# A change to a kernel

A Trainium2 kernel in raw Bass. Each change is traced through the code before it is run; then its result is given, and at the end why.

## The inputs

From the reference program:

~~~python
kernel_name = 'mk_adj_resnorm_d2_adj_128_08a8eb'
_drawn_inputs = setup_inputs
def setup_inputs(seed: int = 0):
    np.random.seed(seed)
    _w = jnp.asarray
    def _rec_inputs():
        import jax
        import jax.numpy as jnp
        _gk = jax.random.key(seed)
        x = -0.000929 + 1 * jax.random.normal(jax.random.fold_in(_gk, 1), (2708, 128), jnp.float32)
        _w = (1.0 + jnp.arange(2708, dtype=jnp.float32)) ** -0.5
        _w = _w / _w.mean()
        _pij = jnp.clip(0.00590842 * _w[:, None] * _w[None, :], 0.0, 1.0)
        _a = jax.random.uniform(jax.random.fold_in(_gk, 2), (2708, 2708)) < _pij
        _af = _a.astype(jnp.float32)
        adj = _af
        return x, adj
    x, adj = _rec_inputs()
    def _L0_gnn_setup():
        import jax, jax.numpy as jnp
        import numpy as np
        N, D = (8192, 128)
        EDGE_PROB = 0.005
        COS_EPS = 1e-08
        key = jax.random.key(seed)
        kx, ka = jax.random.split(key)
        x = jax.random.normal(kx, (N, D), dtype=jnp.float32)
        adj = (jax.random.uniform(ka, (N, N)) < EDGE_PROB).astype(jnp.float32)
        return {'t': jnp.float32(0.0), 'x': x, 'adj': adj, 'alpha': jnp.float32(0.5), 'beta': jnp.float32(1.0)}
    _L0_gnn_all = _L0_gnn_setup()
    _L0_gnn_in = {k: v for k, v in _L0_gnn_all.items() if k in ('t', 'alpha', 'beta', )}
    del _L0_gnn_all
    def _L1_gnn_setup():
        import jax, jax.numpy as jnp
        import numpy as np
        N_NODE = 4096
        N_FEA_IN = 128
        N_FEA_OUT = 128
        key = jax.random.key(seed)
        k_x, k_a, k_w, k_att = jax.random.split(key, 4)
        stdv_w = 1.0 / np.sqrt(N_FEA_OUT)
        stdv_a = 1.0 / np.sqrt(2 * N_FEA_OUT)
        X = jax.random.normal(k_x, (N_NODE, N_FEA_IN), dtype=jnp.float32)
        A = jax.random.uniform(k_a, (N_NODE, N_NODE), dtype=jnp.float32)
        W = jax.random.uniform(k_w, (N_FEA_IN, N_FEA_OUT), minval=-stdv_w, maxval=stdv_w, dtype=jnp.float32)
        a = jax.random.uniform(k_att, (1, 2 * N_FEA_OUT), minval=-stdv_a, maxval=stdv_a, dtype=jnp.float32)
        return {'X': X, 'A': A, 'W': W, 'a': a}
    _L1_gnn_all = _L1_gnn_setup()
    _L1_gnn_in = {k: v for k, v in _L1_gnn_all.items() if k in ('W', 'a', )}
    del _L1_gnn_all
    return {
        "x": x,
        "adj": adj,
        "L0_gnn_t": _L0_gnn_in["t"],
        "L0_gnn_alpha": _L0_gnn_in["alpha"],
        "L0_gnn_beta": _L0_gnn_in["beta"],
        "L1_gnn_W": _L1_gnn_in["W"],
        "L1_gnn_a": _L1_gnn_in["a"],
    }
def setup_inputs(seed=0):
    import zlib
    import numpy as np
    out = dict(_drawn_inputs(seed))
    spreads = {}
    factors = {}
    for name, (base, spread) in spreads.items():
        noise = np.random.default_rng([zlib.crc32(name.encode()), seed]).standard_normal(out[name].shape)
        drawn = base * np.exp(spread * noise) if base else spread * noise
        out[name] = jnp.asarray(drawn.astype(out[name].dtype))
    for name, factor in factors.items():
        out[name] = (out[name] * factor).astype(out[name].dtype)
    return out
~~~

## The kernel

This version passes the check below. Parts that the changes do not touch are left out, as marked.

~~~python
from contextlib import ExitStack
import concourse.bass as bass
from concourse import mybir
P = 128
N = 2708
T = 22
NP = T * P
D = 128
LAST = N - (T - 1) * P
CH = [(c * 452, min(452, N - c * 452)) for c in range(6)]
NC = len(CH)
GRP = [(g * 4, min(4, T - g * 4)) for g in range(6)]
PAIR = [(2 * g, 2) for g in range(T // 2)]
SL = [(0, 6), (6, 6), (12, 6), (18, 4)]
UNITS = [(jt, c) for jt in range(T) for c in range(NC)]
NU = len(UNITS)
XS = 1024.0
SLOPE = 0.01
R1N = 11264
DEG = 456
EARLY = 11
HB = 5
RW = 452
LN_EXP_SET = 6
WN = 2
DS = WN + 1
EMPTY = -2.0 ** 30
MAGIC = 1.5 * 2.0 ** 23
NV5 = 5
TINY = 2.0 ** -64
EMAX = 80.0
NB = 4 * T
LOROWS = 96
BETA_PLAIN = 16.0
LN_EPS = 1e-5
COS_EPS = 1e-8
ALU = mybir.AluOpType
ACT = mybir.ActivationFunctionType
AX = mybir.AxisListType
# ... lines 40 to 45 left out
class Waiting:
    def __init__(self, eng):
        self.eng = eng
        self.met = {}
    def wait_ge(self, sem, value):
        if value > self.met.get(id(sem), 0):
            self.met[id(sem)] = value
            self.eng.wait_ge(sem, value)
    def covered(self):
        return dict(self.met)
    def only(self, met):
        self.met = dict(met)
class Chain:
    def __init__(self, sem):
        self.sem = sem
        self.n = 0
    def step(self, ins):
        self.n += 1
        ins.then_inc(self.sem, 1)
        return self.n
def rows_of(t):
    return P if t < T - 1 else LAST
def adj_resnorm2_kernel(nc, x, adjT, alpha, beta, W, a, rowk, out):
    with ExitStack() as ctx:
        def sb(name, shape, dt=F32):
            return ctx.enter_context(nc.sbuf_tensor(name, shape, dt))
        def sem(name):
            return ctx.enter_context(nc.semaphore(name))
        AT = sb("AT", [P, T, NP], FP8)
        AW = sb("AW", [P, 3, WN, N], FP8)
        FR = sb("FR", [P, 4256])
        EM = sb("EM", [P, T * D // 2])
        R1 = sb("R1", [P, R1N])
        X = sb("X", [P, NP])
        AO = sb("AO", [P, NP])
        XN = sb("XN", [P, NP])
        Wt = sb("Wt", [P, D])
        ident = sb("ident", [P, P])
        ac = sb("ac", [P, 2])[:, :]
        sm = sb("sm", [P, 22])
        st = sb("st", [P, 13, T])
        flag = sb("flag", [1, 1], I32)
        ln = sb("ln", [P, 24])
        ring = sb("ring", [P, 6, RW])
        TL = sb("TL", [P, 2 * RW])
        hb = ring[:, 0:HB, 0:D]
        U = sb("U", [P, P], BF16)
        ones = sb("ones", [P, 1], BF16)
        both = sb("both", [P, P])[:, :]
        iota = sb("iota", [P, P], BF16)
        idx = sb("idx", [P, 4, T], U32)
        kc = sb("kc", [P, 5 + T])
        tab_part, is_u, e_cap, slot0, no_node = (kc[:, q:q + 1] for q in range(5))
        own_tile = kc[:, 5:5 + T]
        win = sb("win", [1, 2 * T + 1], I32)
        RF = ring[:, :, :].rearrange("p s w -> p (s w)")
# ... lines 102 to 108 left out
        PSALL = ctx.enter_context(nc.psum_tensor("PSALL", [P, 8, 512], F32))
# ... lines 110 to 114 left out
        AOT = R1[:, NP:2 * NP]
        ES = R1[:, 2 * NP:3 * NP]
# ... lines 117 to 121 left out
        XWs = X3
# ... lines 123 to 132 left out
        Rw = FR[:, 3378:3378 + WN * T].rearrange("p (q t) -> p q t", q=WN)
        r01w = FR[:, 3422:3422 + WN * T].rearrange("p (q t) -> p q t", q=WN)
# ... lines 135 to 153 left out
        NDEN = T + 2 * DS
        den_f = R1[:, DEN0:DEN0 + T * P]
        den_f3 = den_f.rearrange("p (t j) -> p t j", t=T)
        den_w = R1[:, DEN0:DEN0 + NDEN * P].rearrange("p (t j) -> p t j", t=NDEN)
        den_h = R1[:, DEN0:DEN0 + NDEN * P].bitcast(BF16).rearrange("p (t j c) -> p t j c", t=NDEN, c=2)
        RB1 = DEN0 + NDEN * P
        erb = R1[:, RB1:RB1 + N]
        emptied = EM[:, :].bitcast(BF16)
        sums = [FR[0:NB, q * RW:(q + 1) * RW] for q in range(3)]
        tab = R1[:, RB1 + N:RB1 + N + N // 2].bitcast(BF16)
        rest = RB1 + N + N // 2
        cb3 = cb.rearrange("p (t j) -> p t j", t=T)
        pairs = [RF[:, 0:2 * RW], RF[:, 2 * RW:4 * RW], FR[:, 1408:1408 + 2 * RW], RF[:, 4 * RW:6 * RW]]
        NZ = 4
        tL = [R1[:, rest:rest + 2 * RW], TL[:, :]]
        XWh = X[:, :].bitcast(BF16).rearrange("p (t d c) -> p t d c", t=T, c=2)
        YT = R1[:, 0:NP]
        xpY = R1[:, 2 * NP:3 * NP].bitcast(FP16).rearrange("p (t c d) -> p t c d", t=T, c=2)
        bcol, sig, eal, mone = sm[:, 0:1], sm[:, 1:2], sm[:, 2:3], sm[:, 3:4]
        braw, araw = sm[:, 4:5], sm[:, 5:6]
        half, mhalf = sm[:, 7:8], sm[:, 8:9]
        tiny = sm[:, 9:10]
        onec, colsum = sm[:, 15:16], sm[:, 11:12]
        pm, top = sm[:, 16:17], sm[0:1, 17:18]
        up_x, down_x, up_y, down_y = (sm[:, q:q + 1] for q in range(18, 22))
# ... lines 179 to 211 left out
        s_vals, s_ohl, s_perm = ([sem(f"{n}{k}") for k in "rc"] for n in ("s_vals", "s_ohl", "s_perm"))
        s_both, s_padr, s_lexp, s_thr, s_sU, s_eU, s_wU, s_whi, s_w88, s_blocks = (
            sem(n) for n in ("s_both", "s_padr", "s_lexp", "s_thr", "s_sU", "s_eU", "s_wU", "s_whi", "s_w88", "s_blocks"))
        s_cball, s_cbc, s_mask, s_count, s_win, s_tabs, s_pick, s_ebias, s_tabh, s_tab = (
            sem(n) for n in ("s_cball", "s_cbc", "s_mask", "s_count", "s_win", "s_tabs", "s_pick", "s_ebias",
                             "s_tabh", "s_tab"))
        s_denz, s_dene, s_denb = sem("s_denz"), sem("s_dene"), sem("s_denb")
        s_num, s_ln, s_sub, s_att1, s_alo, s_y, s_xws = (
            sem(n) for n in ("s_num", "s_ln", "s_sub", "s_att1", "s_alo", "s_y", "s_xws"))
# ... lines 221 to 225 left out
        ATd = nc.dram_tensor("ATd", (NP, N // 2), BF16, kind="Internal").ap()
        XWd = nc.dram_tensor("XWd", (NP, D), F32, kind="Internal").ap()
# ... lines 228 to 230 left out
        V, S, G, TE = nc.vector, nc.scalar, nc.gpsimd, nc.tensor
        CONST, ID_OK, PC_OK = 14, 2, 4
        SMALL = [(Wt[:, :], W), (ac, a), (kc[:, :], rowk),
                 (braw, beta.broadcast_to([P, 1])), (araw, alpha.broadcast_to([P, 1]))]
        W_IN = 16 * len(SMALL)
        TAIL = 4
# ... lines 237 to 240 left out
        STEPS = [(kind, t) for t in range(T - 5) for kind in range(2)]
        STEPS += [(kind, t) for kind in (1, 0) for t in range(T - 5, T)]
        STEP = {s: n for n, s in enumerate(STEPS)}
        KEY = [(rcb[:, 0, :], srow), (rcb[:, 1, :], scol)]
        def less_no(n):
            return sum(1 + (t > 0) for _, t in STEPS[:n])
        def wide_of(v):
            (c0, _), (c1, w1) = CH[2 * (v % 3)], CH[2 * (v % 3) + 1]
            return c0, c1 + w1 - c0
        def z_of(v):
            return pairs[v % NZ][:, 0:wide_of(v)[1]]
        def halves_of(v):
            both = z_of(v).bitcast(BF16).rearrange("p (n c) -> p n c", c=2)
            return both[:, :, 1], both[:, :, 0]
        NV = NU // 2
        LAG = 3
        WIN = 5
        FIRST = 4
        out_bank = [(it + 6) % 8 for it in range(T)]
        OBANK, CBANK, EBANK = (6, 4), (2, 3, 4, 5, 0, 1), (4, 5, 7, 4, 5, 7)
        CORDER = (4, 5, 0, 1, 2, 3)
        def moments(it):
            at = 12 + 3 * (it % 4)
            return ln[0:rows_of(it), at:at + 1], ln[0:rows_of(it), at + 1:at + 2], ln[0:rows_of(it), at + 2:at + 3]
# ... lines 265 to 288 left out
        def _(eng):
            gp = Waiting(eng)
            def load_AT(t):
                G.dma_start(AT[:, t, 0:N], adjT[t * P:(t + 1) * P, :]).then_inc(s_AT[t], 16)
# ... lines 293 to 355 left out
            for it in range(T):
# ... lines 357 to 369 left out
                gp.wait_ge(s_rstd, 2 * it + 2)
                G.tensor_scalar(AO3[0:m, it, :], hc[0:m, s, :], mean, rstd, ALU.subtract, ALU.mult).then_inc(s_x1, 1)
            gp.wait_ge(s_xw, len(PAIR))
            gp.wait_ge(s_rc, len(PAIR))
# ... lines 374 to 381 left out
            gp.wait_ge(s_ao, 12)
            def fetch_xw(t):
                G.indirect_dma_start(out=XWs[:, t, :], out_offset=None, in_=XWd,
                                     in_offset=bass.IndirectOffsetOnAxis(ap=idx[:, 1, t:t + 1], axis=0)
                                     ).then_inc(s_AT[t], 16)
            def fetch_rows(jt):
                gp.wait_ge(s_idxw, 1 if jt < FIRST else 2)
                if jt >= 3:
                    gp.wait_ge(s_num, 6 * (jt - 2))
                for q in range(WN):
                    G.indirect_dma_start(out=AW2[:, jt % 3, q, :], out_offset=None, in_=ATd,
                                         in_offset=bass.IndirectOffsetOnAxis(ap=idxw[:, q, jt:jt + 1], axis=0)
                                         ).then_inc(s_AW[jt % 3], 16)
            def split_xw(t):
                gp.wait_ge(s_ohl[0], T)
                gp.wait_ge(s_perm[0], 1)
                gp.wait_ge(s_AT[t], 32)
                if t:
                    gp.wait_ge(s_xws, 3 * t)
                G.tensor_copy(iota[:, :], XWs[:, t, :]).then_inc(s_xws, 1)
                gp.wait_ge(s_xws, 3 * t + 1)
                G.tensor_tensor(XWh[:, t, :, 0], XWs[:, t, :], iota[:, :], ALU.subtract).then_inc(s_xws, 1)
                gp.wait_ge(s_xws, 3 * t + 2)
                G.tensor_copy(XWh[:, t, :, 1], iota[:, :]).then_inc(s_xws, 1)
            gp.wait_ge(s_ATd, 32)
            gp.wait_ge(s_idxc, 1)
            for t in range(6):
                fetch_xw(t)
            for jt in range(2):
                fetch_rows(jt)
            for t in range(2):
                split_xw(t)
            for jt in range(2, T):
                if jt + 4 < T:
                    fetch_xw(jt + 4)
                split_xw(jt)
                fetch_rows(jt)
            gp.wait_ge(s_y, NV)
            gp.wait_ge(s_sub, NV)
            G.memset(YT[:, N:NP], 0.0).then_inc(s_pad, 1)
            for it in range(T):
                m = rows_of(it)
                h = hb[0:m, it % HB, :]
                mean, var, rstd = moments(it)
                gp.wait_ge(s_tail1, TAIL * it + 4)
                G.tensor_scalar(rstd, var, LN_EPS, None, ALU.add).then_inc(s_rstd1, 1)
                gp.wait_ge(s_rstd1, 2 * it + 1)
                G.tensor_tensor(rstd, rstd, mhalf[0:m, :], ALU.pow).then_inc(s_rstd1, 1)
                gp.wait_ge(s_rstd1, 2 * it + 2)
                G.tensor_scalar(h, h, mean, rstd, ALU.subtract, ALU.mult).then_inc(s_fin, 1)
        @block.scalar
        def _(eng):
# ... lines 434 to 445 left out
            av.wait_ge(s_w, W_IN)
            S.activation(eal, araw, ACT.Exp, scale=-1.0).then_inc(s_ealpha, 1)
            def attention(shifted):
                for u, (jt, c) in enumerate(UNITS):
# ... lines 450 to 452 left out
                    if shifted:
                        S.activation(z, z, ACT.Exp).then_inc(s_exp, 1)
                    else:
                        av.wait_ge(s_bcol, 1)
                        S.activation(z, z, ACT.Exp, scale=bcol[0:rows, :]).then_inc(s_exp, 1)
                    av.wait_ge(s_exp, 2 * u + 1)
                    if u >= 6:
# ... lines 460 to 517 left out
            def row_sum(kind, t):
                rows, m = rows_of(t), STEP[kind, t]
                av.wait_ge(s_less, less_no(m + 1))
                av.wait_ge(s_rkset, 1)
                av.wait_ge(s_rowsum, m)
                S.activation(Cb[3][0:rows, 0:(t + 1) * P], Cb[m % 3][0:rows, 0:(t + 1) * P], ACT.Copy,
                             accum_out=racc[kind][0:rows, t:t + 1]).then_inc(s_rowsum, 1)
# ... lines 525 to 539 left out
            av.wait_ge(s_padr, 1)
            S.activation(l_w, srow, ACT.Exp, scale=SLOPE).then_inc(s_lexp, 1)
            av.wait_ge(s_lexp, 1)
            S.activation(lhl[:, 0, :], l_w, ACT.Copy).then_inc(s_lexp, 1)
            row_sum(0, T - 3)
            def spread_out(n):
                t0, nb = GRP[CORDER[n]]
                av.wait_ge(s_cball, n + 1)
                S.activation(cb[:, t0 * P:(t0 + nb) * P], PSALL[:, CBANK[CORDER[n]], 0:nb * P], ACT.Copy).then_inc(s_cbc, 1)
            av.wait_ge(s_sU, 1)
            S.activation(sU, sU, ACT.Exp).then_inc(s_eU, 1)
            spread_out(0)
            spread_out(1)
# ... lines 553 to 559 left out
            def den_exp(jt, wide):
                if not wide:
                    av.wait_ge(s_win, WIN)
                    reg["wide"] = eng.value_load(win[0:1, T + jt:T + jt + 1], min_val=0, max_val=1)
                met = av.covered()
                with eng.If(reg["wide"] == wide):
                    av.wait_ge(s_denz, 3 * (jt + 1))
                    s = T + jt % 2 * DS
                    part = den_w[:, 0:T, :] if wide else den_w[:, s:s + DS, :]
                    S.activation(part, part, ACT.Exp).then_inc(s_dene, 1)
                av.only(met)
            def sums_out(c):
                c0, w = CH[c]
                av.wait_ge(s_blocks, c + 1)
                if c >= 3:
                    av.wait_ge(s_sel, c - 2)
                S.activation(sums[c % 3][:, 0:w], PSALL[0:NB, c, 0:w], ACT.Copy).then_inc(s_sums, 1)
            def table_high(c):
                c0, w = CH[c]
                av.wait_ge(s_sel, c + 1)
                S.activation(tab[:, c0:c0 + w], PSALL[:, c, 0:w], ACT.Copy).then_inc(s_tabh, 1)
# ... lines 581 to 585 left out
            sums_out(3)
            den_exp(0, 0)
            den_exp(0, 1)
            table_high(2)
            def attention_exp(v):
                av.wait_ge(s_c99, 1)
                av.wait_ge(s_sub, v + 1)
                S.activation(z_of(v), z_of(v), ACT.Exp, bias=c99[:, v // 3:v // 3 + 1]).then_inc(s_att1, 1)
            def den_exp_small(jt):
                av.wait_ge(s_denz, 3 * (jt + 1))
                s = T + jt % 2 * DS
                S.activation(den_w[:, s:s + DS, :], den_w[:, s:s + DS, :], ACT.Exp).then_inc(s_dene, 1)
            def layer1(general):
                for v in range(NV):
                    jt, cp = v // 3, v % 3
                    for q in range(2):
                        av.wait_ge(s_num, 2 * v + q + 1)
                        if v >= 2:
                            av.wait_ge(s_sub, v - 1)
                        av.wait_ge(s_const, CONST)
                        S.activation(tL[v % 2][:, q * RW:(q + 1) * RW], PSALL[:, 6 + q, 0:RW], ACT.Ln, bias=tiny).then_inc(s_ln, 1)
                    if v == 0:
                        table_high(3)
                        sums_out(4)
                    if v:
                        attention_exp(v - 1)
                    if general:
                        if cp == 1 and jt + 1 < T:
                            den_exp(jt + 1, 0)
                        if cp == 2 and jt + 1 < T:
                            den_exp(jt + 1, 1)
                    elif cp == 1 and jt + 1 < T:
                        den_exp_small(jt + 1)
                    if v == 1:
                        sums_out(5)
                        table_high(4)
                        table_high(5)
                    if v == 6:
                        S.activation(erb, rb[:, 0:N], ACT.Exp, scale=SLOPE / (1.0 - SLOPE)).then_inc(s_erb, 1)
                attention_exp(NV - 1)
            reg["any"] = eng.value_load(win[0:1, 2 * T:2 * T + 1], min_val=0, max_val=1)
# ... lines 627 to 639 left out
        def _(eng):
            dv = Waiting(eng)
            own = Chain(s_dve)
            def scale_of(n, source, factor, up, down):
                dv.wait_ge(s_scale, 2 * n + 1)
                k = own.step(V.tensor_reduce(top, source[0], AX.X, ALU.max))
                dv.wait_ge(own.sem, k)
                V.tensor_scalar(top, top, 1e-30, None, ALU.max).then_inc(s_top, 1)
                dv.wait_ge(s_scale, 2 * n + 2)
                k = own.step(V.tensor_scalar(down, source[1], factor * 2.0 ** -14, None, ALU.mult))
                dv.wait_ge(own.sem, k)
                V.reciprocal(up, down).then_inc(s_up, 1)
# ... lines 652 to 659 left out
            def split_low(g):
                t0, nb = GRP[g]
                sl = slice(t0 * P, (t0 + nb) * P)
                dv.wait_ge(s_xnh, g + 1)
                V.tensor_tensor(xnl[:, sl], PSALL[:, g % 2, 0:nb * P], xnh[:, sl], ALU.subtract).then_inc(s_xnl, 1)
# ... lines 665 to 772 left out
            def split2(src, dst, up, step):
                V.tensor_scalar(dst[:, :, 0, :], src, up, None, ALU.mult).then_inc(s_xp, 1)
                dv.wait_ge(s_xp, step)
                V.scalar_tensor_tensor(dst[:, :, 1, :], src, up, dst[:, :, 0, :], ALU.mult, ALU.subtract).then_inc(s_xp, 1)
# ... lines 777 to 807 left out
            def norm_in(h, it, sem_, base_):
                m, s = rows_of(it), 6 * (it % 2)
                at = 12 + 3 * (it % 4)
                V.bn_stats(ln[0:m, s:s + 6], h).then_inc(sem_, 1)
                dv.wait_ge(sem_, base_ + 1)
                V.bn_aggr(ln[0:m, at:at + 2], ln[0:m, s:s + 6]).then_inc(sem_, 1)
            def attention_rows(g):
                t0, nb = GRP[g]
                sl = AO3[:, t0:t0 + nb, :]
                dv.wait_ge(s_aoT, g + 1)
                dv.wait_ge(s_dve2, rs_ok)
                V.tensor_tensor(sl, PSALL[:, 6 + g % 2, 0:nb * P].rearrange("p (b d) -> p b d", b=nb),
                                rrs[:, t0:t0 + nb].unsqueeze(2).broadcast_to([P, nb, D]), ALU.mult).then_inc(s_ao, 1)
                dv.wait_ge(s_ao, 2 * g + 1)
                dv.wait_ge(s_xs, 4)
                V.tensor_tensor(sl, sl, X3[:, t0:t0 + nb, :], ALU.subtract).then_inc(s_ao, 1)
# ... lines 824 to 860 left out
            def hots(kind):
                dv.wait_ge(s_iota, 2)
                for t in range(T):
                    V.tensor_scalar(ohl[:, t, :], iota[:, :], wk[:, 3, t:t + 1], None,
                                    ALU.is_equal).then_inc(s_ohl[kind], 1)
            def places(kind):
                V.tensor_scalar(rhs[:, :, 0, :], ohh, pcol, None, ALU.mult).then_inc(s_vals[kind], 1)
                V.tensor_tensor(rhs[:, :, 1, :], ohh, base.unsqueeze(2).broadcast_to([P, T, T]),
                                ALU.mult).then_inc(s_vals[kind], 1)
            def thirds(kind):
                val, f = KEY[kind][1], wk[:, 4, :]
                k = own.step(V.tensor_copy(parts[:, 0, :], val))
                dv.wait_ge(s_dve2, k)
                k = own.step(V.tensor_tensor(f, val, parts[:, 0, :], ALU.subtract))
                dv.wait_ge(s_dve2, k)
                k = own.step(V.tensor_copy(parts[:, 1, :], f))
                dv.wait_ge(s_dve2, k)
                return own.step(V.tensor_tensor(parts[:, 2, :], f, parts[:, 1, :], ALU.subtract))
            def valued(kind, k):
                dv.wait_ge(s_dve2, k)
                for q in range(3):
                    V.tensor_tensor(rhs[:, :, 2 + q, :], ohh, parts[:, q, :].unsqueeze(2).broadcast_to([P, T, T]),
                                    ALU.mult).then_inc(s_vals[kind], 1)
            def in_order(kind, dst):
                ps = PSALL[:, OBANK[kind], 0:NV5 * T].rearrange("p (q t) -> p q t", q=NV5)
                dv.wait_ge(s_perm[kind], 1)
                k = own.step(V.tensor_copy(wk[:, 1, :], ps[:, 2, :]))
                dv.wait_ge(s_dve2, k)
                k = own.step(V.tensor_tensor(wk[:, 1, :], wk[:, 1, :], ps[:, 3, :], ALU.add))
                dv.wait_ge(s_dve2, k)
                return V.tensor_tensor(dst, wk[:, 1, :], ps[:, 4, :], ALU.add)
            def place(kind):
                ps = PSALL[:, OBANK[kind], 0:NV5 * T].rearrange("p (q t) -> p q t", q=NV5)
                dv.wait_ge(s_perm[kind], 1)
                k = own.step(V.tensor_copy(wk[:, 5, :], ps[:, 0, :]))
                dv.wait_ge(s_dve2, k)
                return wk[:, 5, :], ps[:, 1, :]
# ... lines 898 to 944 left out
            def per_node(row):
                return row.unsqueeze(2).broadcast_to([P, T, T])
            def per_tile(row):
                return row.unsqueeze(1).broadcast_to([P, T, T])
# ... lines 949 to 970 left out
            k = own.step(V.tensor_scalar(first_col, first_col, MAGIC, None, ALU.add))
            dv.wait_ge(s_win, 1)
            V.tensor_tensor(nf, nf, n_above, ALU.subtract).then_inc(s_win, 1)
            dv.wait_ge(s_dve2, k)
            first_ok = own.step(V.tensor_scalar(first_col, first_col, -MAGIC, float(P), ALU.add, ALU.mult))
            dv.wait_ge(s_win, 2)
            k = own.step(V.tensor_scalar(kind_, nf, P + 0.5, None, ALU.is_gt))
            V.tensor_scalar(widef, nf, WN * P + 0.5, None, ALU.is_gt).then_inc(s_win, 1)
            dv.wait_ge(s_win, 3)
            dv.wait_ge(s_dve2, k)
            V.tensor_tensor(kind_, kind_, widef, ALU.add).then_inc(s_win, 1)
            k = own.step(V.tensor_reduce(any_wide, widef, AX.X, ALU.max))
            dv.wait_ge(s_win, 4)
            dv.wait_ge(s_dve2, k)
            V.tensor_copy(win[0:1, :], FR[0:1, 3840 + T:3841 + 3 * T]).then_inc(s_win, 1)
            V.memset(tabs[:, 0, 1, T - 1:T], 0.0).then_inc(s_tabs, 1)
            V.memset(tabs[:, 1, 1, T - 1:T], EMPTY).then_inc(s_tabs, 1)
            def without_empty(c):
                c0, w = CH[c]
                dv.wait_ge(s_emptymm, c + 1)
                V.scalar_tensor_tensor(rb[:, c0:c0 + w], rb[:, c0:c0 + w], 1.0 - SLOPE, PSALL[:, EBANK[c], 0:w],
                                       ALU.mult, ALU.add).then_inc(s_rbm, 1)
# ... lines 993 to 1008 left out
            def window_rows(j0, j1, done):
                J = j1 - j0
                parts_ = prod[:, 0:4 * J * T].rearrange("p (k j b) -> p k j b", k=4, j=J)
                k = own.step(V.tensor_tensor(parts_, oh[:, j0:j1, :].unsqueeze(1).broadcast_to([P, 4, J, T]),
                                             tabs[:, :, :, :].rearrange("p v q t -> p (v q) t").unsqueeze(2).broadcast_to([P, 4, J, T]),
                                             ALU.mult))
                dv.wait_ge(s_dve2, k)
                k = own.step(V.tensor_reduce(picked[:, :, j0:j1], parts_, AX.X, ALU.add))
                dv.wait_ge(s_dve2, k)
                V.tensor_scalar(idxw[:, :, j0:j1], picked[:, 0:2, j0:j1], float(N), None, ALU.add).then_inc(s_idxw, 1)
                k = own.step(V.tensor_tensor(outside[:, :, j0:j1], picked[:, 2:4, j0:j1],
                                             above_all[:, j0:j1].unsqueeze(1).broadcast_to([P, WN, J]), ALU.is_gt))
                dv.wait_ge(s_dve2, k)
                V.scalar_tensor_tensor(Rw[:, :, j0:j1], outside[:, :, j0:j1], EMPTY, picked[:, 2:4, j0:j1],
                                       ALU.mult, ALU.add).then_inc(s_pick, 1)
                dv.wait_ge(s_pick, done - 1)
                V.tensor_scalar(r01w[:, :, j0:j1], Rw[:, :, j0:j1], SLOPE, None, ALU.mult).then_inc(s_pick, 1)
            where = {}
            def small_scores(jt):
                s = T + jt % 2 * DS
                if jt >= 2:
                    dv.wait_ge(s_num, 6 * (jt - 1))
                dv.wait_ge(s_pick, 2 if jt < FIRST else 4)
                V.tensor_scalar(den_w[:, s, :], cb3[:, jt, :], e_bias[:, jt:jt + 1], e_cap, ALU.add, ALU.min).then_inc(s_denz, 1)
                for q in range(WN):
                    V.tensor_scalar(den_w[:, s + 1 + q, :], cb3[:, jt, :], Rw[:, q, jt:jt + 1], r01w[:, q, jt:jt + 1],
                                    ALU.add, ALU.max).then_inc(s_denz, 1)
            def small_halves(jt):
                s = T + jt % 2 * DS
                dv.wait_ge(s_dene, jt + 1)
                V.tensor_tensor(den_h[:, s + 1:s + DS, :, 0], den_w[:, s + 1:s + DS, :], den_h[:, s + 1:s + DS, :, 1],
                                ALU.subtract).then_inc(s_denb, 1)
                V.tensor_tensor(den_h[LOROWS:P, s, :, 1], den_w[LOROWS:P, s, :], den_h[LOROWS:P, s, :, 1],
                                ALU.subtract).then_inc(s_denb, 1)
            def den_scores(jt):
                dv.wait_ge(s_win, WIN)
                dv.wait_ge(s_pick, 2 if jt < FIRST else 4)
                dv.wait_ge(s_ebias, 1)
                dv.wait_ge(s_cbc, 6)
                where["wide"] = eng.value_load(win[0:1, T + jt:T + jt + 1], min_val=0, max_val=1)
                met = dv.covered()
                with eng.If(where["wide"] == 0):
                    small_scores(jt)
                dv.only(met)
            def den_halves(jt):
                met = dv.covered()
                with eng.If(where["wide"] == 0):
                    small_halves(jt)
                dv.only(met)
            def den_all(jt):
                met = dv.covered()
                with eng.If(where["wide"] == 1):
                    if jt:
                        dv.wait_ge(s_num, 6 * jt)
                    dv.wait_ge(s_cbc, 6)
                    dv.wait_ge(s_padr, 2)
                    V.tensor_tensor(den_f3, cb3[:, jt, :].unsqueeze(1).broadcast_to([P, T, P]),
                                    srow.unsqueeze(2).broadcast_to([P, T, P]), ALU.add).then_inc(s_denz, 1)
                    dv.wait_ge(s_denz, 3 * jt + 1)
                    V.tensor_tensor(den_f3, den_f3, r01n.unsqueeze(2).broadcast_to([P, T, P]), ALU.max).then_inc(s_denz, 2)
                    dv.wait_ge(s_dene, jt + 1)
                    V.tensor_tensor(den_h[:, 0:T, :, 0], den_f3, den_h[:, 0:T, :, 1], ALU.subtract).then_inc(s_denb, 2)
                dv.only(met)
            def table(c):
                c0, w = CH[c]
                dv.wait_ge(s_tabh, c + 1)
                V.scalar_tensor_tensor(tab[:, c0:c0 + w], tab[:, c0:c0 + w], tab_part, PSALL[:, c, 0:w],
                                       ALU.mult, ALU.add).then_inc(s_tab, 1)
# ... lines 1077 to 1084 left out
            def attention_scores(v):
                c0, w = wide_of(v)
                dv.wait_ge(s_negc, 1)
                dv.wait_ge(s_rbm, 6)
                dv.wait_ge(s_ln, 2 * v + 2)
                if v >= NZ:
                    dv.wait_ge(s_y, v - NZ + 1)
                V.scalar_tensor_tensor(z_of(v), rb[:, c0:c0 + w], negc[:, v // 3:v // 3 + 1], tL[v % 2][:, 0:w],
                                       ALU.max, ALU.subtract).then_inc(s_sub, 1)
            def attention_low(v):
                high, lower = halves_of(v)
                dv.wait_ge(s_att1, v + 1)
                V.tensor_tensor(lower, z_of(v), high, ALU.subtract).then_inc(s_alo, 1)
            def layer1(general):
                for v in range(NV):
                    jt, cp = v // 3, v % 3
                    attention_scores(v)
                    if v:
                        attention_low(v - 1)
                    if jt + 1 < T:
                        if general:
                            if cp == 0:
                                den_scores(jt + 1)
                            if cp == 1:
                                den_halves(jt + 1)
                            if cp == 2:
                                den_all(jt + 1)
                        else:
                            if cp == 0:
                                small_scores(jt + 1)
                            if cp == 1:
                                small_halves(jt + 1)
                    if v == 0:
                        table(3)
                        window_rows(FIRST, T, 4)
                    if v == 1:
                        table(4)
                        table(5)
                attention_low(NV - 1)
            table(2)
            where["any"] = eng.value_load(win[0:1, 2 * T:2 * T + 1], min_val=0, max_val=1)
# ... lines 1126 to 1135 left out
            for p in range(3):
                c0, w = wide_of(p)
                w1 = CH[2 * p + 1][1]
                dv.wait_ge(s_y, NV - 3 + p + 1)
                if w == 2 * RW:
                    V.tensor_tensor(YT[:, c0:c0 + w].rearrange("p (q w) -> p q w", q=2), PSALL[:, 2 * p:2 * p + 2, 0:RW],
# ... lines 1142 to 1151 left out
            dv.wait_ge(s_dve2, k)
            V.scalar_tensor_tensor(pm, up_y, -1.0, down_y, ALU.mult, ALU.max).then_inc(s_pm, 1)
            scale_of(1, (PSALL[0:1, 6, 0:P], PSALL[:, 6, 0:1]), 1.0, up_y, down_y)
            dv.wait_ge(s_up, 2)
            for g, (t0, nb) in enumerate(GRP):
                dv.wait_ge(s_yhi, g + 1)
                V.scalar_tensor_tensor(xpY[:, t0:t0 + nb, 1, :], PSALL[:, g, 0:nb * P].rearrange("p (b d) -> p b d", b=nb), up_y,
                                       xpY[:, t0:t0 + nb, 0, :], ALU.mult, ALU.subtract).then_inc(s_ylo, 1)
            for it in range(T):
                m = rows_of(it)
# ... lines 1162 to 1174 left out
        def _(eng):
            pe = Waiting(eng)
            def scale_of(n, bank):
                pe.wait_ge(s_pm, n + 1)
                pe.wait_ge(s_const, ID_OK)
                TE.transpose(PSALL[0:1, bank, 0:P], pm, ident[:, :]).then_inc(s_scale, 1)
                pe.wait_ge(s_top, n + 1)
                pe.wait_ge(s_const, CONST)
                TE.matmul(PSALL[:, bank, 0:1], orow, top, start=True, stop=True).then_inc(s_scale, 1)
# ... lines 1184 to 1196 left out
            def logits(jt, c, b):
                rows, (c0, w) = rows_of(jt), CH[c]
                pe.wait_ge(s_xnl, 6)
                for k, (lh, rh) in enumerate(((xnh, xnh), (xnh, xnl), (xnl, xnh))):
                    m = TE.matmul(PSALL[0:rows, b, 0:w], lh[:, jt * P:jt * P + rows], rh[:, c0:c0 + w],
                                  start=(k == 0), stop=(k == 2))
                return m
# ... lines 1204 to 1260 left out
            def spread(it):
                for k, (t0, nt) in enumerate(SL):
                    pe.wait_ge(s_xp, 3 * (k + 1))
                    for jt in range(t0, t0 + nt):
                        ins = TE.matmul(PSALL[:, it % 4, 0:2 * D], AT[:, jt, it * P:(it + 1) * P], xp[:, jt, :, :].rearrange("p c d -> p (c d)"),
                                        start=(jt == 0), stop=(jt == T - 1))
                ins.then_inc(s_spread, 1)
# ... lines 1268 to 1299 left out
            def col_sums(kind, t):
                rows, m = rows_of(t), STEP[kind, t]
                pe.wait_ge(s_less, less_no(m + 1))
                if t == 0:
                    pe.wait_ge(s_rs, 2)
                    pe.wait_ge(s_ao, 9)
                    TE.matmul(PSALL[:, 6 - kind, 0:T], U[0:1, :], U[0:1, 0:T], start=True, stop=False)
                for b in range(t + 1):
                    ins = TE.matmul(PSALL[:, 6 - kind, b:b + 1], Cb[m % 3][0:rows, b * P:(b + 1) * P],
                                    ones[0:rows, :], start=False, stop=(t == T - 1 and b == t))
                ins.then_inc(s_rkmm, 1)
# ... lines 1311 to 1354 left out
            def ordered(kind):
                pe.wait_ge(s_vals[kind], 5)
                for t in range(T):
                    pe.wait_ge(s_ohl[kind], t + 1)
                    ins = TE.matmul(PSALL[:, OBANK[kind], 0:NV5 * T], ohl[:, t, :],
                                    rhs[:, t, :, :].rearrange("p q b -> p (q b)"),
                                    start=(t == 0), stop=(t == T - 1))
                ins.then_inc(s_perm[kind], 1)
            def block_sums(c):
                c0, w = CH[c]
                pe.wait_ge(s_w88, 3)
                pe.wait_ge(s_idxc, 1)
                pe.wait_ge(s_cbc, c + 1)
                if c >= 4:
                    pe.wait_ge(s_rbm, c)
                for t in range(T):
                    m = TE.matmul(PSALL[0:NB, c, 0:w], w88[:, t, :], AT[:, t, c0:c0 + w], start=(t == 0), stop=(t == T - 1))
                m.then_inc(s_blocks, 1)
            def spread_c(g):
                t0, nb = GRP[g]
                pe.wait_ge(s_c99, 1)
                pe.wait_ge(s_idxc, 1)
                for q in range(nb):
                    m = TE.matmul(PSALL[:, CBANK[g], q * P:(q + 1) * P], c99[:, t0 + q:t0 + q + 1].broadcast_to([P, P]),
                                  ident[:, :], start=True, stop=True)
                m.then_inc(s_cball, 1)
            def empties(c):
                c0, w = CH[c]
                pe.wait_ge(s_wE, 3 + T)
                pe.wait_ge(s_gset, 5)
                pe.wait_ge(s_cbc, 6)
                pe.wait_ge(s_win, 2)
                if c >= 3:
                    pe.wait_ge(s_rbm, c - 2)
                TE.matmul(PSALL[:, EBANK[c], 0:w], onesb, emptied[:, c0:c0 + w], start=True, stop=True).then_inc(s_emptymm, 1)
            def both_parts(c):
                c0, w = CH[c]
                pe.wait_ge(s_sums, c + 1)
                pe.wait_ge(s_both, 4)
                TE.matmul(PSALL[:, c, 0:w], both[0:NB, :], sums[c % 3][:, 0:w], start=True, stop=True).then_inc(s_sel, 1)
# ... lines 1395 to 1399 left out
            pe.wait_ge(s_ncs, 1)
            TE.matmul(PSALL[:, 7, 0:T - 1], lasts[:, 0, :], ncs[:, 0:T - 1], start=True, stop=True).then_inc(s_ends, 1)
            TE.matmul(PSALL[:, 7, T - 1:T], lasts[:, 1, :], ncs[:, T - 1:T], start=True, stop=True).then_inc(s_ends, 1)
            TE.matmul(PSALL[:, 7, T:2 * T], selr, ncs, start=True, stop=True).then_inc(s_ends, 1)
            for g in CORDER:
                spread_c(g)
# ... lines 1406 to 1424 left out
            reg, kinds = {}, {}
            def small_sums(v, tiles):
                jt, s = v // 3, T + v // 3 % 2 * DS
                for h in range(2):
                    b, (c0, w) = 6 + h, CH[2 * (v % 3) + h]
                    if v and 0 in tiles:
                        pe.wait_ge(s_ln, 2 * v - 1 + h)
                    for q in tiles:
                        for part in (1, 0):
                            TE.matmul(PSALL[:, b, 0:w], den_h[:, s + 1 + q, :, part], AW[:, jt % 3, q, c0:c0 + w],
                                      start=(q == 0 and part == 1), stop=False)
            def table_sums(v):
                s = T + v // 3 % 2 * DS
                for h in range(2):
                    b, (c0, w) = 6 + h, CH[2 * (v % 3) + h]
                    TE.matmul(PSALL[:, b, 0:w], den_h[:, s, :, 1], tab[:, c0:c0 + w], start=False, stop=True).then_inc(s_num, 1)
            def wide_sums(v):
                for h in range(2):
                    b, (c0, w) = 6 + h, CH[2 * (v % 3) + h]
                    if v:
                        pe.wait_ge(s_ln, 2 * v - 1 + h)
                    for t in range(T):
                        for part in (1, 0):
                            m = TE.matmul(PSALL[:, b, 0:w], den_h[:, t, :, part], AT[:, t, c0:c0 + w],
                                          start=(t == 0 and part == 1), stop=(t == T - 1 and part == 0))
                    m.then_inc(s_num, 1)
            def num(v, general):
                jt = v // 3
                if v % 3 == 0:
                    kinds[jt] = eng.value_load(win[0:1, jt:jt + 1], min_val=0, max_val=2)
                pe.wait_ge(s_denb, 2 * (jt + 1))
                pe.wait_ge(s_AW[jt % 3], 16 * WN * (jt // 3 + 1))
                pe.wait_ge(s_rbm, NC)
                pe.wait_ge(s_tab, min(2 * v + 2, NC))
                if general:
                    met = pe.covered()
                    with eng.If(kinds[jt] == 2):
                        wide_sums(v)
                    pe.only(met)
                    with eng.If(kinds[jt] == 1):
                        small_sums(v, (0, 1))
                        table_sums(v)
                    pe.only(met)
                    with eng.If(kinds[jt] == 0):
                        small_sums(v, (0,))
                        table_sums(v)
                    pe.only(met)
                else:
                    small_sums(v, (0,))
                    met = pe.covered()
                    with eng.If(kinds[jt] == 1):
                        small_sums(v, (1,))
                    pe.only(met)
                    table_sums(v)
            def xw_product(p):
                jt, high, lower = p // 3, *halves_of(p)
                pe.wait_ge(s_alo, p + 1)
                pe.wait_ge(s_xws, 3 * (jt + 1))
                for q in range(2):
                    c = 2 * (p % 3) + q
                    part_of = slice(q * RW, q * RW + CH[c][1])
                    for k, (part, att) in enumerate(((1, high), (1, lower), (0, high))):
                        m = TE.matmul(PSALL[:, c, 0:CH[c][1]], XWh[:, jt, :, part], att[:, part_of],
                                      start=(jt == 0 and k == 0), stop=(jt == T - 1 and k == 2))
                m.then_inc(s_y, 1)
            def layer1(general):
                for v in range(NV + LAG):
                    if v == 2:
                        both_parts(5)
                    if v < NV:
                        num(v, general)
                    if v == 0:
                        both_parts(3)
                        block_sums(4)
                    if v == 1:
                        block_sums(5)
                        both_parts(4)
                    if v >= LAG:
                        xw_product(v - LAG)
            pe.wait_ge(s_win, WIN)
            reg["any"] = eng.value_load(win[0:1, 2 * T:2 * T + 1], min_val=0, max_val=1)
            met = pe.covered()
# ... lines 1507 to 1512 left out
            for g, (t0, nb) in enumerate(GRP):
                pe.wait_ge(s_YTd, min(NC, ((t0 + nb) * P - 1) // CH[0][1] + 1))
                if g == 5:
                    pe.wait_ge(s_pad, 2)
# ... lines 1517 to 1520 left out
            def output(it, jt):
                return TE.matmul(PSALL[:, out_bank[it], 0:2 * D], AT[:, jt, it * P:(it + 1) * P], xpY[:, jt, :, :].rearrange("p c d -> p (c d)"),
                                 start=(jt == 0), stop=(jt == T - 1))
# ... lines 1524 to 1536 left out
def kernel(x, adj, L0_gnn_t, L0_gnn_alpha, L0_gnn_beta, L1_gnn_W, L1_gnn_a):
# ... lines 1538 to 1544 left out
    at = np.zeros((NP, N), adj.dtype)
# ... lines 1546 to 1561 left out
    args = [nc.dram_tensor(f"in_{k}", v.shape, mybir.dt.from_np(v.dtype), kind="ExternalInput").ap()
            for k, v in arrays.items()]
    args.append(nc.dram_tensor("out_0", (N, D), F32, kind="ExternalOutput").ap())
# ... lines 1565 to 1568 left out
~~~

## The check

Each version is built for the chip and then run in the instruction-level simulator with its race detector on. The run must end, and the outputs must be finite and agree with the reference within bounds. A version can fail by a data race, a semaphore race, a deadlock, NaN or inf, wrong values, a read of memory that it has not written, or a refusal by the build. The simulator fills memory that was never written with NaN and refuses most reads of bytes that still belong to an earlier tile.

## Change 1, to the kernel above

~~~diff
--- before.py
+++ after.py
@@ -88,6 +88,7 @@
         ln = sb("ln", [P, 24])
         ring = sb("ring", [P, 6, RW])
         TL = sb("TL", [P, 2 * RW])
+        XW2 = sb("XW2", [P, 4, 2, D], BF16)
         hb = ring[:, 0:HB, 0:D]
         U = sb("U", [P, P], BF16)
         ones = sb("ones", [P, 1], BF16)
@@ -166,7 +167,6 @@
         pairs = [RF[:, 0:2 * RW], RF[:, 2 * RW:4 * RW], FR[:, 1408:1408 + 2 * RW], RF[:, 4 * RW:6 * RW]]
         NZ = 4
         tL = [R1[:, rest:rest + 2 * RW], TL[:, :]]
-        XWh = X[:, :].bitcast(BF16).rearrange("p (t d c) -> p t d c", t=T, c=2)
         YT = R1[:, 0:NP]
         xpY = R1[:, 2 * NP:3 * NP].bitcast(FP16).rearrange("p (t c d) -> p t c d", t=T, c=2)
         bcol, sig, eal, mone = sm[:, 0:1], sm[:, 1:2], sm[:, 2:3], sm[:, 3:4]
@@ -393,16 +393,12 @@
                                          in_offset=bass.IndirectOffsetOnAxis(ap=idxw[:, q, jt:jt + 1], axis=0)
                                          ).then_inc(s_AW[jt % 3], 16)
             def split_xw(t):
-                gp.wait_ge(s_ohl[0], T)
-                gp.wait_ge(s_perm[0], 1)
                 gp.wait_ge(s_AT[t], 32)
-                if t:
-                    gp.wait_ge(s_xws, 3 * t)
-                G.tensor_copy(iota[:, :], XWs[:, t, :]).then_inc(s_xws, 1)
-                gp.wait_ge(s_xws, 3 * t + 1)
-                G.tensor_tensor(XWh[:, t, :, 0], XWs[:, t, :], iota[:, :], ALU.subtract).then_inc(s_xws, 1)
-                gp.wait_ge(s_xws, 3 * t + 2)
-                G.tensor_copy(XWh[:, t, :, 1], iota[:, :]).then_inc(s_xws, 1)
+                if t >= 4:
+                    gp.wait_ge(s_y, 3 * (t - 3))
+                G.tensor_copy(XW2[:, t % 4, 1, :], XWs[:, t, :]).then_inc(s_xws, 1)
+                gp.wait_ge(s_xws, 2 * t + 1)
+                G.tensor_tensor(XW2[:, t % 4, 0, :], XWs[:, t, :], XW2[:, t % 4, 1, :], ALU.subtract).then_inc(s_xws, 1)
             gp.wait_ge(s_ATd, 32)
             gp.wait_ge(s_idxc, 1)
             for t in range(6):
@@ -411,11 +407,40 @@
                 fetch_rows(jt)
             for t in range(2):
                 split_xw(t)
-            for jt in range(2, T):
-                if jt + 4 < T:
-                    fetch_xw(jt + 4)
-                split_xw(jt)
-                fetch_rows(jt)
+            def halves(jt):
+                s = T + jt % 2 * DS
+                kind = eng.value_load(win[0:1, jt:jt + 1], min_val=0, max_val=2)
+                gp.wait_ge(s_dene, jt + 1)
+                met = gp.covered()
+                with eng.If(kind == 1):
+                    G.tensor_tensor(den_h[:, s + 1:s + DS, :, 0], den_w[:, s + 1:s + DS, :], den_h[:, s + 1:s + DS, :, 1],
+                                    ALU.subtract).then_inc(s_denb, 1)
+                gp.only(met)
+                with eng.Else():
+                    G.tensor_tensor(den_h[:, s + 1, :, 0], den_w[:, s + 1, :], den_h[:, s + 1, :, 1], ALU.subtract).then_inc(s_denb, 1)
+                gp.only(met)
+                gp.wait_ge(s_denb, 2 * jt + 1)
+                G.tensor_tensor(den_h[LOROWS:P, s, :, 1], den_w[LOROWS:P, s, :], den_h[LOROWS:P, s, :, 1],
+                                ALU.subtract).then_inc(s_denb, 1)
+            def layer1(general):
+                for jt in range(2, T):
+                    fetch_rows(jt)
+                    if not general:
+                        halves(jt - 1)
+                    if jt + 4 < T:
+                        fetch_xw(jt + 4)
+                    split_xw(jt)
+                if not general:
+                    halves(T - 1)
+            gp.wait_ge(s_win, WIN)
+            any_is_wide = eng.value_load(win[0:1, 2 * T:2 * T + 1], min_val=0, max_val=1)
+            met = gp.covered()
+            with eng.If(any_is_wide == 0):
+                layer1(False)
+            gp.only(met)
+            with eng.Else():
+                layer1(True)
+            gp.only(met)
             gp.wait_ge(s_y, NV)
             gp.wait_ge(s_sub, NV)
             G.memset(YT[:, N:NP], 0.0).then_inc(s_pad, 1)
@@ -592,9 +617,14 @@
                 av.wait_ge(s_sub, v + 1)
                 S.activation(z_of(v), z_of(v), ACT.Exp, bias=c99[:, v // 3:v // 3 + 1]).then_inc(s_att1, 1)
             def den_exp_small(jt):
+                kind = eng.value_load(win[0:1, jt:jt + 1], min_val=0, max_val=2)
                 av.wait_ge(s_denz, 3 * (jt + 1))
                 s = T + jt % 2 * DS
-                S.activation(den_w[:, s:s + DS, :], den_w[:, s:s + DS, :], ACT.Exp).then_inc(s_dene, 1)
+                met = av.covered()
+                with eng.If(kind == 1):
+                    S.activation(den_w[:, s + 2, :], den_w[:, s + 2, :], ACT.Exp)
+                av.only(met)
+                S.activation(den_w[:, s:s + 2, :], den_w[:, s:s + 2, :], ACT.Exp).then_inc(s_dene, 1)
             def layer1(general):
                 for v in range(NV):
                     jt, cp = v // 3, v % 3
@@ -1024,15 +1054,27 @@
                 dv.wait_ge(s_pick, done - 1)
                 V.tensor_scalar(r01w[:, :, j0:j1], Rw[:, :, j0:j1], SLOPE, None, ALU.mult).then_inc(s_pick, 1)
             where = {}
-            def small_scores(jt):
+            kinds = {}
+            def score(jt, q):
+                s = T + jt % 2 * DS
+                return V.tensor_scalar(den_w[:, s + 1 + q, :], cb3[:, jt, :], Rw[:, q, jt:jt + 1], r01w[:, q, jt:jt + 1],
+                                       ALU.add, ALU.max)
+            def small_scores(jt, usual):
                 s = T + jt % 2 * DS
                 if jt >= 2:
                     dv.wait_ge(s_num, 6 * (jt - 1))
                 dv.wait_ge(s_pick, 2 if jt < FIRST else 4)
+                if usual:
+                    kinds[jt] = eng.value_load(win[0:1, jt:jt + 1], min_val=0, max_val=2)
+                    met = dv.covered()
+                    with eng.If(kinds[jt] == 1):
+                        score(jt, 1)
+                    dv.only(met)
+                    score(jt, 0).then_inc(s_denz, 2)
+                else:
+                    for q in range(WN):
+                        score(jt, q).then_inc(s_denz, 1)
                 V.tensor_scalar(den_w[:, s, :], cb3[:, jt, :], e_bias[:, jt:jt + 1], e_cap, ALU.add, ALU.min).then_inc(s_denz, 1)
-                for q in range(WN):
-                    V.tensor_scalar(den_w[:, s + 1 + q, :], cb3[:, jt, :], Rw[:, q, jt:jt + 1], r01w[:, q, jt:jt + 1],
-                                    ALU.add, ALU.max).then_inc(s_denz, 1)
             def small_halves(jt):
                 s = T + jt % 2 * DS
                 dv.wait_ge(s_dene, jt + 1)
@@ -1048,7 +1090,7 @@
                 where["wide"] = eng.value_load(win[0:1, T + jt:T + jt + 1], min_val=0, max_val=1)
                 met = dv.covered()
                 with eng.If(where["wide"] == 0):
-                    small_scores(jt)
+                    small_scores(jt, False)
                 dv.only(met)
             def den_halves(jt):
                 met = dv.covered()
@@ -1111,9 +1153,7 @@
                                 den_all(jt + 1)
                         else:
                             if cp == 0:
-                                small_scores(jt + 1)
-                            if cp == 1:
-                                small_halves(jt + 1)
+                                small_scores(jt + 1, True)
                     if v == 0:
                         table(3)
                         window_rows(FIRST, T, 4)
@@ -1448,6 +1488,13 @@
                             m = TE.matmul(PSALL[:, b, 0:w], den_h[:, t, :, part], AT[:, t, c0:c0 + w],
                                           start=(t == 0 and part == 1), stop=(t == T - 1 and part == 0))
                     m.then_inc(s_num, 1)
+            def tile_sums(v):
+                small_sums(v, (0,))
+                met = pe.covered()
+                with eng.If(kinds[v // 3] == 1):
+                    small_sums(v, (1,))
+                pe.only(met)
+                table_sums(v)
             def num(v, general):
                 jt = v // 3
                 if v % 3 == 0:
@@ -1461,30 +1508,20 @@
                     with eng.If(kinds[jt] == 2):
                         wide_sums(v)
                     pe.only(met)
-                    with eng.If(kinds[jt] == 1):
-                        small_sums(v, (0, 1))
-                        table_sums(v)
-                    pe.only(met)
-                    with eng.If(kinds[jt] == 0):
-                        small_sums(v, (0,))
-                        table_sums(v)
+                    with eng.Else():
+                        tile_sums(v)
                     pe.only(met)
                 else:
-                    small_sums(v, (0,))
-                    met = pe.covered()
-                    with eng.If(kinds[jt] == 1):
-                        small_sums(v, (1,))
-                    pe.only(met)
-                    table_sums(v)
+                    tile_sums(v)
             def xw_product(p):
                 jt, high, lower = p // 3, *halves_of(p)
                 pe.wait_ge(s_alo, p + 1)
-                pe.wait_ge(s_xws, 3 * (jt + 1))
+                pe.wait_ge(s_xws, 2 * (jt + 1))
                 for q in range(2):
                     c = 2 * (p % 3) + q
                     part_of = slice(q * RW, q * RW + CH[c][1])
                     for k, (part, att) in enumerate(((1, high), (1, lower), (0, high))):
-                        m = TE.matmul(PSALL[:, c, 0:CH[c][1]], XWh[:, jt, :, part], att[:, part_of],
+                        m = TE.matmul(PSALL[:, c, 0:CH[c][1]], XW2[:, jt % 4, part, :], att[:, part_of],
                                       start=(jt == 0 and k == 0), stop=(jt == T - 1 and k == 2))
                 m.then_inc(s_y, 1)
             def layer1(general):
~~~

### Trace

1. Hunks in order.
- New SBUF `XW2` [P,4,2,D] BF16; the `XWh` view of `X` is removed.
- `split_xw`: waits on `s_ohl[0]`, `s_perm[0]` and two of the three on its own `s_xws` go. It now has two instructions into slot t%4, plus an `s_y` wait from t=4.
- GpSimd: new `halves(jt)` on `den_h`/`den_w` with `s_dene` and `s_denb`. The jt loop moves inside If/Else on `win`.
- ScalarE: `den_exp_small` loads the kind and makes the exp of s+2 conditional, with no increment.
- VectorE: `score`, and `small_scores(jt, usual)` with `s_denz` +2 then +1. `small_halves` leaves the usual path.
- TensorE: `tile_sums`, an Else for kinds 0 and 1, the `s_xws` count 2(jt+1), and `XW2` as stationary operand.
- Partly left out: attention, kernel, maxima, rank_steps, settle, xw_part. The verdict rests on the printed lines.

2. Space. `XW2` adds 4·2·128·2 = 2048 bytes. The printed buffers come to about 198198 bytes, so about 200246 after. The Trainium skill's SBUF page gives about 208 KiB (212992) usable. Lines 102 to 108 are left out, so the total cannot be closed, but growth is small.

3. `XW2` contents. `XWs = X3` is the X buffer, so the old code had to stage through `iota`; the new target is separate. `G.tensor_copy(XW2[:, t % 4, 1, :], ...)` makes the high half, and the subtract writes part 0. TensorE uses `(1, high), (1, lower), (0, high)` with `XW2[:, jt % 4, part, :]`: same meaning, 128 columns, bf16. The subtract reads what the previous Pool instruction wrote and waits `s_xws >= 2t+1`. Before it there are exactly 2t+1 increments in program order, so all are needed. Closed.

4. Is slot reuse safe? t=4 overwrites slot 0 after `s_y >= 3`: products 0, 1, 2, all of tile 0. t=21 waits 54: products to 53, tile 17, and 17%4 = 21%4 = 1. TensorE reads tile jt after `s_xws >= 2(jt+1)`: 2 for tile 0, 44 for tile 21, the total posted. `XWs[:, t, :]` is guarded by `s_AT[t] >= 32`. Fetches cover 0..5, then 6..21 at jt=2..17, each before its split. Closed.

5. Removed waits. `s_ohl[0]` and `s_perm[0]` protected `iota`, which is no longer written here. Did `fetch_rows(2)` lean on them? It now follows `gp.wait_ge(s_win, WIN)` and waits `s_idxw >= 1`, whose producer `window_rows` comes late in VectorE's program, after the `in_order`/`place` waits on `s_perm`. `fetch_rows(0)` and `(1)` stood before those waits already. The calls that join them are left out, but nothing printed breaks the order.

6. Counts of `s_denz`. Usual path: optional `score(jt,1)` with none, `score(jt,0)` +2, the bias row +1, making 3. ScalarE waits 3(jt+1): 6 for tile 1, 66 for tile 21. General path: 1+1+1, and `den_all` adds 1+2. Could the uncounted `score(jt,1)` be unfinished at 3(jt+1)? It is ahead of both counted instructions on VectorE, which the skill's PSUM page calls a strict FIFO queue. The drain between ops is no visibility fence for a same-engine reader, but the reader here is ScalarE, behind the last increment. The page gives FIFO without spelling out completion for this pair. The existing per-v increments of `s_sub`, with no wait on each other, need the same order, so a small doubt remains.

7. The same question on ScalarE: the exp of `den_w[:, s + 2, :]` has no increment, then the exp of `s:s+2` carries `s_dene`. Bytes are disjoint and Pool reads after `s_dene >= jt+1`. The same argument as step 6 applies.

8. Does anyone read an unwritten s+2 when the kind is 0? ScalarE then exps s and s+1, Pool's Else takes s+1 only, and TensorE runs `small_sums(v, (0,))`, meaning s+1, with q=1 only under `kinds == 1`. Both engines and VectorE load the same `win` entry. `win` is written before `WIN`; VectorE and ScalarE passed that wait in `den_scores`/`den_exp`, and Pool has an explicit one. Tile 0 still goes through the full-width VectorE and ScalarE path. NaN exposure is closed.

9. `s_denb`. Tile 0: two from VectorE. Tile jt: Pool posts 2jt+1, then 2jt+2; the second waits `2*jt+1`. Can Pool's tile-1 increments overtake VectorE's tile-0 ones? Pool needs `s_dene >= 2`, that needs `s_denz >= 6`, posted by VectorE after its tile-0 halves. The order holds. Both Pool branches post one increment, so kinds 0 and 1 agree. General mode keeps VectorE's pair, and Pool skips `halves`.

10. Overwrite of den slots. `small_scores(jt)` waits `s_num >= 6(jt-1)`: for jt=2 that is 6, tile 0 finished. TensorE had waited `s_denb`, so Pool and ScalarE work on tile jt-2 is behind it too. The dropped `s_dene` wait on VectorE is covered by that chain.

11. Operands of `halves`: SBUF only, fp32 minus bf16 into bf16, as `split_xw` already did on Pool; partitions 96 to 127 in the second. Each element's half-word is written over its own word, with no shift. Both instructions touch disjoint slots.

12. Deadlock, first trips. Pool jt=2: `fetch_rows(2)` has no `s_num` wait; `halves(1)` needs `s_dene` 2, given by ScalarE at v=1 after `s_num` 4. Of `s_denb`, TensorE v=1 needs only 2. TensorE v=3 needs `s_denb` 4, given then. Pool jt=3: `s_num` 6 (v=2), `halves(2)` from ScalarE at v=4, needing `s_num` 10 and `s_denb` 4. jt=4: `s_num` 12, `halves(3)` at v=7 after `s_denb` 6, then `s_y >= 3`, product 2 at v=5.

13. Middle, jt=12: `fetch_rows` needs `s_num` 60 (v=29); `halves(11)` needs ScalarE at v=31, where TensorE needs tile 10's halves, done one trip earlier. The products up to v=31 reach p=28, tile 9, split already. `split_xw(12)` needs `s_y` 27, p=26 at v=29. Last: jt=21 needs `s_num` 114; `halves(20)` ScalarE at v=58; `split_xw(21)` `s_y` 54 at v=56; `halves(21)` ScalarE at v=61. TensorE v=63 then proceeds. No cycle.

14. AW: `fetch_rows(jt)` overwrites slot jt%3 after tile jt-3 is finished, `s_num >= 6(jt-2)`. Fine.

15. General TensorE path: Else covers kinds 0 and 1. `tile_sums` starts banks 6 and 7 with q=0, part 1, after the `s_ln` waits, then adds q=1, then `table_sums` with `start=False` and the increment. Each bank holds one group. `pe.only(met)` restores what is known after each branch. `gp.only(met)` between If and Else emits nothing.

16. Weighing. No fault was found. The riskiest new access is Pool's read of `den_w` s+2, whose score and exp carry no increment; `gp.wait_ge(s_dene, jt + 1)`, posted by the following exp on a FIFO queue, closes it. Remaining risk is left-out lines that may count `s_xws`, and DMAs inside Pool branches. The forecast is a pass.

Verdict before the run: it passes the check (chance of passing: 80 in 100).

### Result

The version failed with a data race.

~~~text
RaceCondition: Serialization hazard (Pool instruction with Q7 core 6 reading SBUF partitions 96-111 then Pool instruction with Q7 core 0 reading SBUF partitions 96-111): the earlier instruction completes at semaphore $129 >= 32 and engine Pool has only waited for $129 >= 0 when the current instruction issues; two Q7 cores both reading, or both writing, the same 16 SBUF partitions at the same time can corrupt data and hang the Pool engine (seen on trn2 hardware). Make the Pool engine wait for the earlier instruction's completion before it issues the current one.
Earlier instruction:
I-944 :  PL DMACopy out=[dt.bfloat16@AW_set+4062:[[8124, 128], [1, 1354]]] in=[dt.bfloat16@ATd_set:[[1354, 2816], [1, 1354]], dt.uint32@FR_set+3489:[[4256, 128], [1, 1]], R[Pool_last_index_942]] queue=qPoolDynamic mode=Copy oob_is_err=True cce_op=AluOpType.bypass single_packet=False ant_dge_precooked=False  update:S[s_AW1]+=16
Current instruction:
I-988 :  PL TensorTensor wait:S[s_denb]>=3 out=[dt.bfloat16@R1_set+2174505:[[22528, 32], [2, 128]]] in=[dt.float32@R1_set+1087252:[[11264, 32], [1, 128]], dt.bfloat16@R1_set+2174505:[[22528, 32], [2, 128]]] op=AluOpType.subtract  update:S[s_denb]++1
~~~

## Trying a fix

The message sets a row fetch against `halves(1)`. `AW_set+4062` is slot 1, q=1, so I-944 is the last DMA of `fetch_rows(1)`, complete at `s_AW[1] >= 32`; it reads `idxw` on 128 partitions, 96-111 through core 6. I-988, waiting `s_denb>=3`, is the new `G.tensor_tensor(den_h[LOROWS:P, s, :, 1], ...)`. Pool cores are counted from the operand's start, partition 96, so core 0 reads 96-111. No Pool wait on `s_AW[1]` stands between. Step 11 named the partitions but not the cores. Waits on Pool would have to cover every outstanding fetch, and later full-height instructions would need one too. Only this instruction starts off partition 0 in the changed Pool code, so VectorE, which has no such cores, should take it; the other halves stay on Pool.

~~~diff
--- before.py
+++ after.py
@@ -420,7 +420,4 @@
                     G.tensor_tensor(den_h[:, s + 1, :, 0], den_w[:, s + 1, :], den_h[:, s + 1, :, 1], ALU.subtract).then_inc(s_denb, 1)
                 gp.only(met)
-                gp.wait_ge(s_denb, 2 * jt + 1)
-                G.tensor_tensor(den_h[LOROWS:P, s, :, 1], den_w[LOROWS:P, s, :], den_h[LOROWS:P, s, :, 1],
-                                ALU.subtract).then_inc(s_denb, 1)
             def layer1(general):
                 for jt in range(2, T):
@@ -1076,4 +1073,9 @@
                         score(jt, q).then_inc(s_denz, 1)
                 V.tensor_scalar(den_w[:, s, :], cb3[:, jt, :], e_bias[:, jt:jt + 1], e_cap, ALU.add, ALU.min).then_inc(s_denz, 1)
+            def low_rows(jt):
+                s = T + jt % 2 * DS
+                dv.wait_ge(s_dene, jt + 1)
+                V.tensor_tensor(den_h[LOROWS:P, s, :, 1], den_w[LOROWS:P, s, :], den_h[LOROWS:P, s, :, 1],
+                                ALU.subtract).then_inc(s_denb, 1)
             def small_halves(jt):
                 s = T + jt % 2 * DS
@@ -1081,6 +1083,5 @@
                 V.tensor_tensor(den_h[:, s + 1:s + DS, :, 0], den_w[:, s + 1:s + DS, :], den_h[:, s + 1:s + DS, :, 1],
                                 ALU.subtract).then_inc(s_denb, 1)
-                V.tensor_tensor(den_h[LOROWS:P, s, :, 1], den_w[LOROWS:P, s, :], den_h[LOROWS:P, s, :, 1],
-                                ALU.subtract).then_inc(s_denb, 1)
+                low_rows(jt)
             def den_scores(jt):
                 dv.wait_ge(s_win, WIN)
@@ -1155,4 +1156,6 @@
                             if cp == 0:
                                 small_scores(jt + 1, True)
+                            if cp == 1:
+                                low_rows(jt + 1)
                     if v == 0:
                         table(3)
~~~

All changed Pool instructions now start at partition 0, so each core keeps its own 16 partitions. `s_denb` still gains two per tile, in the usual path from tile 1 on one from Pool and one from VectorE. Both follow `s_dene`, which follows TensorE's wait for the previous tile's pair, so counts cannot mix. VectorE again waits for `s_dene` at `cp == 1`, as before the change. The remaining risk is the uncounted conditional score and exp, plus left-out lines; a pass is likelier. Chance of passing: 77 in 100.

The patched version passed the check.

The run confirms that, with the 32-partition subtract on VectorE, neither this race nor another is reported; the patched version was not run on a chip. It cures the fault: the changed Pool code has no operand left that starts off partition 0. It gives up part of the change: one of two subtractions per tile returns to VectorE, with its `s_dene` wait. The printed lines show no other such place to mend.

## Why change 1 failed

The deciding rule comes from the message: two Q7 cores must not both read, or both write, the same 16 SBUF partitions at once. Before the change the 96-127 subtract ran on VectorE in `small_halves`, and the printed Pool compute operands start at partition 0, so each core kept its own partitions. A chip is exposed too: the Trainium skill's GPSIMD page says consecutive Pool instructions are no barrier between cores.

The trace in hindsight. Step 11 went wrong. It wrote "SBUF only, fp32 minus bf16 into bf16, as `split_xw` already did on Pool; partitions 96 to 127 in the second" and closed on memory, dtype and disjoint slots. It assumed that a Pool operand may start at any partition without a new ordering. `split_xw` starts at partition 0, so the comparison did not cover this case.

The code showed the rest: `fetch_rows` and `fetch_xw` issue gathers from the same engine, and `gp.wait_ge(s_AW[...])` appears nowhere in the printed Pool lines. Step 12 walked Pool through `fetch_rows(2)` and then `halves(1)` but checked only for deadlock, never which earlier Pool work was still in flight. Step 16 then named the read of `den_w` s+2 as the riskiest new access.

The counts of steps 6 and 9 hold and carry over to the patched version, which still posts two on `s_denb` per tile.

To carry over. When a partition-sliced instruction moves to Pool, check its start partition: if it is not 0, list every earlier Pool instruction still in flight, indirect DMAs included, and require a Pool wait or an explicit drain that covers each one in which a different core accesses the same 16 partitions in the same direction. Later Pool instructions that reach those partitions through another core need a wait or an explicit drain that covers the moved instruction in the same way.
